# A change to a kernel

A Trainium2 kernel in Tile. Each change is traced through the code before it is run; then its result is given, and at the end why.

## The kernel

This version passes the check below. Parts that the changes do not touch are left out, as marked.

~~~python
import math
from contextlib import ExitStack, nullcontext
from types import SimpleNamespace
import numpy as np
import concourse.bass as bass
import concourse.tile as tile
from concourse import bass_isa, mybir
from concourse._compat import with_exitstack
from concourse.masks import make_identity
F32 = mybir.dt.float32
F32R = mybir.dt.float32r
BF16 = mybir.dt.bfloat16
# ... lines 13 to 17 left out
P = 128
NT = 16
NG = 4
GT = 4
GN = GT * P
UT = 2
UN = UT * P
S = 64
# ... lines 26 to 46 left out
def col(K, name, i=0):
    at = COL_AT[name] + i
    return K.cols[:, at : at + 1]
BANKS = {"s": 2, "t": 2, "c1": 1, "c2": 1, "g": 1, "n": 1}
def bank(K, tag, shape, dt=F32):
    if tag == "c":
        K.cturn = not K.cturn
        tag = "c2" if K.cturn else "c1"
    if tag == "1":
        tag = "c1"
    if tag == "2":
        tag = "c2"
    return K.ps.tile(shape, dt, tag=tag, name=f"{tag}_ps", bufs=BANKS[tag])
class Task:
    def __init__(self, steps):
        self.steps = steps
    def step(self):
        return next(self.steps, StopIteration) is not StopIteration
    def finish(self):
        while self.step():
            pass
def interleave(K, units, depth=2, lag=1, rate=1):
    units = iter(units)
    running, more, wait = [], True, 0
    while running or more:
        if more and wait <= 0 and len(running) < depth:
            unit = next(units, None)
            if unit is None:
                more = False
            else:
                running.append(unit)
# ... lines 78 to 80 left out
        for _ in range(rate):
            for tasks in (K.behind, K.beside):
                if tasks and not tasks[0].step():
                    tasks.pop(0)
class Later:
    def __init__(self, K):
        self.__dict__.update(K=K, nc=self, vector=self)
    def __setattr__(self, name, value):
        setattr(self.K, name, value)
    def __getattr__(self, name):
        K = self.__dict__["K"]
        if hasattr(K, name):
            return getattr(K, name)
        if not hasattr(K.nc.vector, name) or name in ENGINES:
            return getattr(K.nc, name)
        def call(*args, **kwargs):
            step = getattr(K.nc.vector, name)(*args, **kwargs)
            in_turn(K, [K.mark, step])
            return step
        return call
ENGINES = ("vector", "scalar", "gpsimd", "tensor", "sync")
def ln_moments(K, pool, xg, own=""):
# ... lines 103 to 105 left out
    mv = pool.tile([P, n, 2], F32, name=f"ln_mv{own}")
# ... lines 107 to 110 left out
def rsqrt(K, pool, v, name):
    out = pool.tile(list(v.shape), F32, name=name)
    K.nc.gpsimd.tensor_tensor(out, v, K.neghalf.to_broadcast(list(v.shape)), ALU.pow)
    return out
def ln_stats(K, pool, xg, own=""):
    mv = ln_moments(K, pool, xg, own)
    rs = pool.tile([P, xg.shape[1]], F32, name="ln_rs")
    K.nc.vector.tensor_scalar(rs, mv[:, :, 1], EPS, None, ALU.add)
    return mv, rsqrt(K, pool, rs, f"ln_rstd{own}")
# ... lines 120 to 123 left out
def ln_apply(K, out, xg, mv, rstd, after=None):
    for t in range(xg.shape[1]):
        step = K.nc.vector.tensor_scalar(
            out[:, t, :], xg[:, t, :], mv[:, t, 0:1], rstd[:, t : t + 1], ALU.subtract, ALU.mult
        )
        if after:
            in_turn(K, [after, step])
    return step
def normed(K, pool, xg, name, tag="", stats=None, after=None):
    mv, rstd = stats or ln_stats(K, pool, xg)
    xn = pool.tile(list(xg.shape), F32, name=name, tag=tag or name)
    K.normed = ln_apply(K, xn, xg, mv, rstd, after)
    return xn
def turned(K, src, tag, dt=F32):
    n = src.shape[1]
    ps = bank(K, tag, [P, n, P], dt)
    for t in range(n):
        K.nc.tensor.transpose(ps[:, t, :], src[:, t, :], K.identr if dt == F32R else K.ident)
    return ps.rearrange("p t k -> p (t k)")
def split(K, pool, src, name, engine=None, bufs=None, after=None):
# ... lines 144 to 150 stand in the diff
        K.mark = first
    K.split_end = (engine or nc.gpsimd).tensor_tensor(lo, src, hi.bitcast(F32), ALU.subtract)
    return hi, lo
def load_split(K, pool, name, shape, src, tmp, tag, after=None, minus=None):
    raw = tmp.tile(shape, F32, name=f"{name}_raw", tag=tag)
    for part, place in src(raw) if callable(src) else ((raw, src),):
        K.nc.sync.dma_start(part, place)
    if minus is not None:
        K.nc.scalar.mul(raw[:, minus, :], raw[:, minus, :], -1.0)
    return split(K, pool, raw, name, after=after)
def mm3(K, ps, w, x, start, stop):
    for i, (a, b) in enumerate(((0, 0), (1, 0), (0, 1))):
        step = K.nc.tensor.matmul(ps, w[a], x[b], start=start and i == 0, stop=stop and i == 2)
# ... lines 164 to 166 left out
def bias_row(K, pool, terms, name, tag="n"):
    nc = K.nc
    ps = bank(K, tag, [P, P])
    for i, (vec, mat) in enumerate(terms):
        nc.tensor.matmul(
            ps, vec.to_broadcast([P, P]), mat, start=(i == 0), stop=(i == len(terms) - 1)
# ... lines 173 to 176 left out
def top2(K, pool, lg, below, name):
# ... lines 178 to 181 left out
    for i in range(2):
# ... lines 183 to 185 left out
        nc.vector.tensor_tensor(s, lg, m.unsqueeze(2).to_broadcast(full), ALU.is_equal)
        nc.vector.tensor_tensor(s, s, K.rank.unsqueeze(1).to_broadcast(full), ALU.mult)
# ... lines 188 to 190 left out
        nc.vector.tensor_tensor(hot, s, ms.unsqueeze(2).to_broadcast(full), ALU.is_equal)
# ... lines 192 to 195 left out
        hots.append(hot)
        tops.append(m)
    return hots, tops
def constants(K, pool):
    nc = K.nc
    K.ident = pool.tile([P, P], F32, name="ident")
    make_identity(nc, K.ident)
    K.identb = pool.tile([P, P], BF16, name="identb")
    nc.vector.tensor_copy(K.identb, K.ident)
    K.pair_mask = pool.tile([P, GT, P], BF16, name="pair_mask")
# ... lines 206 to 208 left out
    K.neghalf = pool.tile([P, 1], F32, name="neghalf")
    nc.vector.memset(K.neghalf, -0.5)
def later_constants(K, pool):
    nc = K.nc
    K.identr = pool.tile([P, P], F32R, name="identr")
    nc.vector.tensor_copy(K.identr, K.ident)
    K.half = pool.tile([P, NCOL], F32, name="half_cols")
    in_turn(K, [K.lat0, nc.vector.tensor_scalar(K.half, K.cols, 0.5, None, ALU.mult)])
    K.rank = pool.tile([P, 8], F32, name="rank")
    for e in range(8):
        nc.vector.memset(K.rank[:, e : e + 1], float(8 - e))
# ... lines 220 to 223 left out
def l0_products(K, out, left, right, hf, tags=("s", "t"), after=None):
    ps = [bank(K, tag, [P, 4, P]) for tag in tags]
    for j in range(4):
        for r in range(2):
            rows = slice(r * S, (r + 1) * S)
            step = K.nc.tensor.matmul(ps[r][:, j, :], left[rows, 4 * hf + j, :], right[rows, 4 * hf + j, :], start=True, stop=True)
            if after is not None:
# ... lines 231 to 236 stand in the diff
        tc.tile_pool(name="l0x_w", bufs=1, reuse_waits="tile") as wp,
        tc.tile_pool(name="l0x_g", bufs=2, reuse_waits="tile") as gp,
        tc.tile_pool(name="l0x_t", bufs=L0_BUFS, reuse_waits="tile") as tp,
    ):
        C = SimpleNamespace(gp=gp, tp=tp, tok={}, keys={}, G={})
        C.A = tuple(wp.tile([P, 16, P], F32R, name=f"A_{n}") for n in ("hi", "lo"))
        C.N = wp.tile([P, 16, P], F32, name="N")
        with tc.tile_pool(name="first", bufs=1, side="right", reuse_waits="tile") as first:
            l0_load(K, C, 0)
            keep_warm(K, bank(K, "1", [P, 512]), WARM_START)
            w = {n: first.tile([P, 8, P], F32, name=n) for n in ("WqT", "WkT", "WvT", "Wo")}
            from_dram = {n: ins[f"L0_xattn_{n}"].rearrange("(c p) d -> p c d", p=P) for n in w}
            half = [slice(4 * hf, 4 * hf + 4) for hf in range(2)]
            gains = wp.tile([P, 2, P], F32, name="gains")
            K.kv_gamma, K.kv_beta = gains[:, 0, :], gains[:, 1, :]
            for hf in range(2):
                nc.sync.dma_start(w["WqT"][:, half[hf], :], from_dram["WqT"][:, half[hf], :])
                nc.scalar.dma_start(w["WkT"][:, half[hf], :], from_dram["WkT"][:, half[hf], :])
                if hf == 0:
                    nc.sync.dma_start(gains, ins["gains"])
            l0_load(K, C, 1)
            K.cols = K.load(K.const, "cols", [P, NCOL], ins["cols"])
            nc.sync.dma_start(w["WvT"], from_dram["WvT"])
            nc.scalar.dma_start(w["Wo"], from_dram["Wo"])
            heads = lambda t, hf, r: t.rearrange("p (c r) d -> p r c d", r=2)[:, r, half[hf], :]
            def take_A(ps, hf, r):
                hi, lo = (heads(a, hf, r) for a in C.A)
# ... lines 264 to 272 stand in the diff
            with tc.issue_after(K.projected.ins):
                for hf in range(2):
                    l0_products(K, lambda ps, hf, r: nc.scalar.copy(heads(C.N, hf, r), ps), w["WvT"], w["Wo"], hf, N_TAGS)
        mid_begin(K)
        units = [(q, t, hf, b) for q in range(8) for t in range(2) for hf in range(2) for b in range(2)]
        interleave(K, (Task(l0_unit(K, C, *u)) for u in units), L0_DEPTH, L0_LAG, L0_RATE)
def l0_load(K, C, q):
# ... lines 280 to 288 stand in the diff
    with K.tc.issue_after(K.lat0.ins) if q == 1 else nullcontext():
        mv = ln_moments(K, gp, tok)
    rs = gp.tile([P, GT], F32, name="ln_rs")
    nc.vector.tensor_scalar(rs[0:S, :], mv[0:S, :, 1], EPS, None, ALU.add)
    nc.vector.tensor_scalar(rs[S:P, :], mv[S:P, :, 1], 1.0 + EPS, EPS * EPS, ALU.mult, ALU.add)
    ln_apply(K, tok, tok, mv, rsqrt(K, gp, rs, "ln_rstd"))
    full = [P, GT, P]
    engine = nc.vector if q == 0 else nc.gpsimd
    engine.tensor_tensor(tok, tok, K.kv_gamma.unsqueeze(1).to_broadcast(full), ALU.mult)
    engine.tensor_tensor(tok, tok, K.kv_beta.unsqueeze(1).to_broadcast(full), ALU.add)
    kvT = gp.tile(full, F32, name="kvT", bufs=3)
    ps = bank(K, "1", full)
    for b in range(GT):
        turn = nc.tensor.transpose(ps[:, b, :], tok[:, b, :], K.ident)
    nc.scalar.copy(kvT, ps)
    latp = split(K, gp, kvT[:, :, S : 2 * S], "latT", nc.vector)
    if q == 0:
        K.turn0, K.lat0 = turn, K.split_end
    tokp = split(K, gp, tok, "tokp", bufs=3)
    C.keys[q] = (kvT, latp, tokp)
def l0_project(K, C, q, n, tag="g"):
    nc = K.nc
    if n == 0:
        C.G[q] = C.gp.tile([P, 4, 16, S], F32, name="G")
    ps = bank(K, tag, [P, 2, 4, S])
    for i in range(2):
        step = mm3(K, ps[:, i, :, :], both(C.A, lambda a: a[:, 2 * n + i, :]), C.keys[q][1], True, True)
    if n == 3:
        K.projected = step
    nc.scalar.copy(C.G[q][:, :, 2 * n : 2 * n + 2, :], ps.rearrange("p h b s -> p b h s"))
def l0_unit(K, C, q, t, hf, b):
    nc, tp = K.nc, C.tp
    n = 4 * t + 2 * hf + b
# ... lines 322 to 324 left out
    if n == 0 and q + 2 < 8:
        l0_load(K, C, q + 2)
        if q == 0:
            for g in range(NG):
                x = K.x[g] = K.const.tile([P, GT, P], F32, name=f"x{g}")
                in_turn(K, [K.tok_step, K.nc.sync.dma_start(x, K.tokens(K.ins["x"], g))])
    if n == 2 and q + 2 < 8:
        l0_inputs(K, C, q + 2)
    if (hf, b) == (0, 0):
        C.Ct = C.gp.tile([P, 16, P], F32, name="Ct", bufs=1)
    Ct = C.Ct
    ps = bank(K, "s", [P, 4, P])
    for j in range(4):
        h = 8 * hf + 2 * j
        nc.tensor.matmul(ps[:, j, :], G[:, bb, h : h + 2, :].rearrange("p h s -> p (h s)"), kvT[:, bb, :], start=True, stop=True)
    nm = tp.tile([P, 4], F32, name="nm")
    K.mark = nc.vector.tensor_reduce(nm, ps, AX.X, ALU.max, negate=True)
    e = tp.tile([P, 4, P], F32, name="e")
    rs = tp.tile([P, 4], F32, name="rs")
    if n % L0_EVERY:
        nc.vector.tensor_tensor(e, ps, nm.unsqueeze(2).to_broadcast([P, 4, P]), ALU.add)
# ... lines 346 to 354 left out
    nc.gpsimd.tensor_tensor(e, e, rs.unsqueeze(2).to_broadcast([P, 4, P]), ALU.mult)
    yield
    ps = bank(K, "t", [P, 4, P])
    for j in range(4):
        nc.tensor.transpose(ps[:, j, :], e[:, j, :], K.ident)
    hi = tp.tile([P, 4, P], F32R, name="pT_hi", bufs=2)
    lo = tp.tile([P, 4, P], F32R, name="pT_lo", bufs=2)
    nc.scalar.copy(hi, ps)
    nc.vector.tensor_tensor(lo, ps, hi.bitcast(F32), ALU.subtract)
    yield
    ps = bank(K, "1", [P, 8, S])
    mm3(K, ps.rearrange("p h s -> p (h s)"), both(tokp, lambda x: x[:, bb, :]), both((hi, lo), lambda x: x.rearrange("p j k -> p (j k)")), True, True)
    nc.scalar.copy(Ct[:, 8 * hf : 8 * hf + 8, b * S : (b + 1) * S], ps)
    if (hf, b) == (1, 1):
        x = K.x[q // 2][:, (q % 2) * 2 + t, :]
        ps = bank(K, "g", [P, P])
        for h in range(16):
            nc.tensor.matmul(ps, Ct[:, h, :], C.N[:, h, :], start=(h == 0), stop=(h == 15))
        nc.vector.tensor_tensor(x, ps, x, ALU.add)
# ... lines 374 to 391 stand in the diff
    q = K.load(gp, "b", [P, 4, P], K.ins["L0_ffn_fc2_q"].rearrange("(c p) d -> p c d", p=P), I32)
    s = K.load(gp, "c", [P, 4, P], K.ins["L0_ffn_fc2_scales"].partition_broadcast(P))
    K.w2 = wp.tile([P, 4, P], F32, name="w2")
    nc.vector.tensor_scalar(K.w2, q, -128.0, 0.25, ALU.add, ALU.mult)
    nc.gpsimd.tensor_tensor(K.w2, K.w2, s, ALU.mult)
    K.b2 = bias_row(K, wp, [(col(K, "L0_ffn_fc2_bias"), K.ident)], "b2")
    nc.vector.tensor_scalar(K.b2, K.b2, 0.5, None, ALU.mult)
    yield
    all3 = gp.tile([P, 3, P], F32, name="w3", tag="d")
    w = {n: all3[:, i, :] for i, n in enumerate(("Wq", "Wk", "Wv"))}
    for n, t in w.items():
        nc.sync.dma_start(t, K.ins[f"L1_xattn_{n}"])
    K.Wo1 = K.load(wp, "Wo1", [P, P], K.ins["L1_xattn_Wo"])
    scale = 1.0 / math.sqrt(128.0)
    K.A1 = wp.tile([P, P], F32, name="A1")
    K.c1 = wp.tile([P, 1], F32, name="c1")
    ps = bank(K, "n", [P, 3, P])
    nc.tensor.matmul(ps[:, 0, :], w["Wq"], w["Wk"], start=True, stop=True)
    nc.tensor.matmul(ps[:, 1, :], w["Wv"], K.Wo1, start=True, stop=True)
    nc.tensor.matmul(ps[:, 2, 0:1], w["Wk"], col(K, "L1_xattn_bq"), start=True, stop=True)
    nc.vector.tensor_scalar(K.A1, ps[:, 0, :], scale, None, ALU.mult)
    K.N1 = wp.tile([P, P], F32, name="N1")
    nc.vector.tensor_copy(K.N1, ps[:, 1, :])
    nc.vector.tensor_scalar(K.c1, ps[:, 2, 0:1], scale, None, ALU.mult)
# ... lines 416 to 422 stand in the diff
    full = [P, GT, P]
    def tile(tag, shape=full, dt=F32, bufs=None):
        return gp.tile(shape, dt, tag=tag, name=tag, bufs=bufs)
    ctx = tile("ctx")
    nc.sync.dma_start(ctx, K.tokens(K.ins["ctx_1024"], g))
    ps = turned(K, ctx, "n")
    K.ctxT[g] = K.const.tile([P, GN], F32, name=f"ctxT{g}")
    nc.scalar.copy(K.ctxT[g], ps)
# ... lines 431 to 435 left out
    ps = turned(K, h, "n")
    hT = tile("b", [P, GN])
    hi, lo = tile("c", [P, GN], F32R), tile("d", [P, GN], F32R)
    nc.scalar.activation(hi, ps, AF.Identity, bias=col(K, "L0_ffn_ln_beta"), scale=col(K, "L0_ffn_ln_gamma"))
# ... lines 440 to 446 left out
    nc.gpsimd.tensor_tensor(xn, xn, K.b2.unsqueeze(1).to_broadcast(full), ALU.add)
# ... lines 448 to 450 left out
        ps = bank(K, W1_TAGS[c % len(W1_TAGS)], [P, GN])
# ... lines 452 to 454 left out
        nc.scalar.activation(th, ps, AF.Tanh, bias=half_col(K, "L0_ffn_fc1_bias", c), scale=half_col(K, "L0_ffn_fc1_scales", c))
# ... lines 456 to 458 left out
    ps = bank(K, "n", full)
# ... lines 460 to 465 left out
    ps = turned(K, qn, "n")
    qT = tile("b", [P, GN])
    nc.scalar.copy(qT, ps)
    yield
    ps = bank(K, "n", [P, GN])
    nc.tensor.matmul(ps, K.A1, qT, start=True, stop=True)
    G = tile("c", [P, GN])
    nc.scalar.activation(G, ps, AF.Identity, bias=K.c1)
    nc.gpsimd.tensor_tensor(xg, xg, K.bo1.unsqueeze(1).to_broadcast(full), ALU.add)
    yield
    ps = bank(K, "n", full)
# ... lines 477 to 480 left out
    ps = bank(K, "n", full)
    nc.tensor.matmul(ps, K.identb, K.pair_mask, start=True, stop=False)
# ... lines 483 to 486 left out
    nc.vector.tensor_reduce(nm, ps, AX.X, ALU.max, negate=True)
# ... lines 488 to 493 left out
    ps = turned(K, e, "n")
    pT = tile("a", [P, GN])
    nc.scalar.copy(pT, ps)
    yield
    ps = bank(K, "n", [P, GN])
# ... lines 499 to 502 left out
    nc.scalar.copy(CT, ps)
    yield
    ps = bank(K, "n", full)
# ... lines 506 to 511 left out
    K.beside.append(Task(l1_ffn_router(K, gp, g)))
def l1_ffn_weights(K, pool, tmp):
    nc, ins = K.nc, K.ins
    K.rt = tmp.tile([P, GT, P], F32R, name="rt")
    nc.gpsimd.memset(K.rt.bitcast(F32), 0.0)
    nc.gpsimd.tensor_copy(K.rt, K.rt.bitcast(F32))
    K.w_r1 = K.load(K.moe_r, "w_r1", [P, 32], ins["L1_ffn_w_r1"])
    K.w_r2 = K.load(K.moe_r, "w_r2", [P, 32], ins["L1_ffn_w_r2"])
    K.w_h2 = K.load(pool, "w_h2", [P, 4], ins["L1_ffn_w_h2"])
    K.w_h1 = pool.tile([P, P], F32, name="w_h1")
    for i in range(4):
        nc.sync.dma_start(K.w_h1[:, 32 * i : 32 * i + 32], ins["L1_ffn_w_h1"])
    K.sw = pool.tile([P, 1], F32, name="sw")
    nc.scalar.activation(K.sw, half_col(K, "L1_ffn_shared_weight"), AF.Tanh)
    nc.vector.tensor_scalar(K.sw, K.sw, 0.5, 0.5, ALU.mult, ALU.add)
    K.rw = pool.tile([P, 1], F32, name="rw")
    nc.vector.tensor_scalar(K.rw, K.sw, -0.5, 0.5, ALU.mult, ALU.add)
    at = COL_AT["L1_ffn_b_r2"]
    K.br2 = bias_row(K, K.moe_r, [(K.cols[:, at : at + 1], K.ident)], "br2")
    yield
    K.w1p = load_split(K, K.moe_1, "w1e", [P, 2, 512], K.chunks(ins["L1_ffn_expert_w1"]), tmp, "y", minus=1)
    yield
    halves = [slice(r * S, (r + 1) * S) for r in range(2)]
    K.ws1p = load_split(
        K, K.moe_1, "ws1", [P, 2, P], lambda raw: [(raw[:, :, half], K.chunks(ins["L1_ffn_w_s1"])) for half in halves],
        tmp, "b", minus=1,
    )
    K.ws2p = load_split(K, pool, "ws2", [P, 384], lambda raw: [(raw[half, :], ins["L1_ffn_w_s2"]) for half in halves], tmp, "c")
    at = COL_AT["L1_ffn_b_s1"]
    K.bs1 = pool.tile([P, 1], F32, name="bs1")
    for half in halves:
        nc.sync.dma_start(K.bs1[half, :], ins["cols"][0:S, at : at + 1])
    K.wf1 = K.load(pool, "wf1", [P, 256], ins["L1_ffn_w_f1"])
    yield
    hi = K.b2p = pool.tile([P, 2, 384], F32R, name="b2r_hi")
    nc.gpsimd.memset(hi.bitcast(F32), 0.0)
    nc.scalar.copy(hi, hi.bitcast(F32))
# ... lines 549 to 555 stand in the diff
    nc.scalar.copy(K.selp, K.selp.bitcast(F32))
    sel = ins["sel"].rearrange("p (c n) -> p c n", n=P)
    for i, tag in enumerate(("b", "c")):
        chunks = slice(i * 3, (i + 1) * 3)
# ... lines 560 to 567 stand in the diff
    raw = K.load(tmp, "d", [P, 2, P], K.chunks(ins["L1_ffn_w_f2"]))
    K.wf2 = pool.tile([P, 2, P], F32, name="wf2")
    nc.gpsimd.tensor_tensor(K.wf2, raw, row.unsqueeze(1).to_broadcast([P, 2, P]), ALU.mult)
    yield
    K.bf2 = pool.tile([P, 1], F32, name="bf2")
    nc.vector.tensor_tensor(K.bf2, col(K, "L1_ffn_b_f2"), half_col(K, "L1_ffn_integration_weight"), ALU.mult)
    K.w2p = load_split(K, K.moe_2, "w2e", [P, 4, 384], K.chunks(ins["L1_ffn_expert_w2"]), tmp, "y")
# ... lines 575 to 578 left out
HSPLIT = lambda nc: nc.scalar.copy
# ... lines 580 to 598 left out
def half_col(K, name, i=0):
    at = COL_AT[name] + i
    return K.half[:, at : at + 1]
def l1_ffn(K, ctx):
    nc, tc = K.nc, K.tc
    with ExitStack() as stack:
        mp = [stack.enter_context(tc.tile_pool(name=f"l1f_m{i}", bufs=1, reuse_waits="tile")) for i in range(MASK_BUFS)]
        C = SimpleNamespace(mp=mp)
        units = [Task(l1_ffn_unit(K, C, g, u)) for g in range(NG) for u in range(GT // UT)]
        tail = K.behind.pop()
        while K.behind:
            K.behind.pop(0).finish()
        for unit in units[:MASK_BUFS]:
            unit.step()
        behind = [Task(l1_ffn_behind(K, ctx, tail))]
        with (
            tc.tile_pool(name="l1f_p", bufs=G_BUFS, reuse_waits="tile") as C.pp,
            tc.tile_pool(name="l1f_g", bufs=2, reuse_waits="tile") as C.gp,
            tc.tile_pool(name="l1f_t", bufs=T_BUFS, reuse_waits="tile") as C.ep,
            tc.tile_pool(name="l1f_hh", bufs=1, reuse_waits="tile") as C.hh,
            tc.tile_pool(name="l1f_mh", bufs=MH_BUFS, reuse_waits="tile") as C.mh,
            tc.tile_pool(name="l1f_h", bufs=2, reuse_waits="tile") as C.h,
            tc.tile_pool(name="l1f_ml", bufs=MH_BUFS, reuse_waits="tile") as C.ml,
        ):
            K.behind.extend(behind)
            interleave(K, units, L1F_DEPTH, L1F_LAG, L1F_RATE)
            for task in behind:
                task.finish()
            K.behind.clear()
def l1_ffn_behind(K, ctx, tail):
    yield from tail.steps
# ... lines 630 to 634 left out
    yield from range(PREP_AT)
    later = Later(K)
    yield from heads_weights(later, prep)
    early = ctx.enter_context(K.tc.tile_pool(name="early", bufs=1, side="right", reuse_waits="tile"))
    tp = ctx.enter_context(K.tc.tile_pool(name="early_t", bufs=1, side="right", reuse_waits="tile"))
    for g in EARLY_CTX:
        yield from heads_context(later if E_LATER else K, early, tp, g, E_TAGS[g])
    K.turned0 = queries(K, tp, 0, 0, ("ctx_hi", "ctx_lo"))
# ... lines 643 to 646 left out
def l1_ffn_router(K, sp, g):
    nc = K.nc
    full = [P, GT, 8]
    tag = ROUTER_TAGS[g == NG - 1]
    xn = normed(K, sp, K.x[g], "xn")
    ps = turned(K, xn, tag)
    xT = K.route.tile([P, GN], F32, name=f"xT{g}")
    nc.scalar.copy(xT, ps)
    yield
    K.xT[g] = xT
    ps = bank(K, tag, [P, P])
# ... lines 658 to 660 left out
    nc.scalar.activation(hr, ps, AF.Gelu, bias=col(K, "L1_ffn_b_r1"))
    yield
    ps = bank(K, tag, full)
    nc.tensor.matmul(ps, hr, K.w_r2, start=True, stop=True)
    lg = sp.tile(full, F32, name="lg")
    nc.vector.tensor_tensor(lg, ps, K.br2[:, 0:8].unsqueeze(1).to_broadcast(full), ALU.add)
# ... lines 667 to 676 left out
        hi = rt[:, :, 64 * k + 8]
# ... lines 678 to 680 left out
    ps = turned(K, rt, tag, F32R)
    rT = K.route.tile([P, GN], F32R, name=f"rT{g}")
    nc.vector.tensor_copy(rT, ps)
    K.rT[g] = rT
def l1_ffn_unit(K, C, g, u):
    nc = K.nc
    tags = EARLY_TAGS if g * (GT // UT) + u < MASK_BUFS else LATE_TAGS
    turn = iter(range(5))
    tok = slice(u * UN, (u + 1) * UN)
    xT = K.xT[g][:, tok]
    rT = K.rT[g][:, tok]
    slot = MASK_BUFS - 1 - (g * (GT // UT) + u) % MASK_BUFS
    mask = C.mp[slot].tile([P, 4, 2, UN], FP8, name="mask")
    cw = C.mp[slot].tile([P, 2, UN], F32, name="cw")
    for c in range(4):
        ps = bank(K, tags[next(turn) % len(tags)], [P, 2, UN])
        for k in range(2):
            nc.tensor.matmul(ps[:, k, :], K.selp[:, 4 * k + c, :], rT, start=True, stop=True)
        nc.scalar.activation(mask[:, c, :, :], ps, AF.Copy, saturate=False)
    ps = bank(K, tags[next(turn) % len(tags)], [P, 2, UN])
    for k in range(2):
        nc.tensor.matmul(ps[:, k, :], K.selp[:, 8 + k, :], rT, start=True, stop=True)
    nc.scalar.copy(cw, ps)
    yield
    gp, ep = C.gp, C.ep
# ... lines 706 to 708 left out
    for it in range(2):
# ... lines 710 to 712 left out
        for c in range(0, 4, 2):
# ... lines 714 to 724 left out
            nc.vector.tensor_tensor(m, h.unsqueeze(2).to_broadcast(full), mask[:, c : c + 2, :, :], ALU.mult)
            HSPLIT(nc)(hi, m)
            nc.vector.tensor_tensor(lo, m, hi.bitcast(F32), ALU.subtract)
            mh.append((hi, lo))
        ps = bank(K, "s", [P, UN])
        for k, part in enumerate(parts):
            mm3(K, ps, both(K.ws1p, lambda w: w[:, k, :]), part, k == 0, k == len(parts) - 1)
        nc.scalar.activation(hs, ps, AF.Gelu, bias=K.bs1)
# ... lines 733 to 737 left out
        be = ep.tile([P, 3, UN], F32, name="be", bufs=T_BUFS)
        ta = ep.tile([P, 3, UN], F32, name="ta", bufs=T_BUFS) if it else None
        def slots(o):
            ps = bank(K, "c", [P, 2, UN])
            cols = slice(o * P, (o + 1) * P)
            for n, (hi, lo) in enumerate(mh):
                for part, x in ((0, hi), (1, hi), (0, lo)):
                    for i in range(2):
                        first, last = (n, i) == (0, 0) and part == 0 and x is hi, (n, i) == (1, 1) and x is lo
                        nc.tensor.matmul(ps, K.w2p[part][:, 2 * n + i, cols], x[:, i, :, :], start=first, stop=last)
                        if first:
# ... lines 749 to 754 left out
        def tanh(out, ps, own, o):
            nc.scalar.activation(out[:, 1:3, :], ps, AF.Tanh, scale=0.5)
            nc.scalar.activation(out[:, 0, :], own, AF.Tanh, bias=half_col(K, "L1_ffn_b_s2", o), scale=0.5)
        own = bank(K, "g", [P, 2, UN])
        for i in range(2):
            shared(own[:, i, :], 1 + i)
        ps = slots(1)
        step = [nc.scalar.activation(be[:, 1:3, :], ps, AF.Softplus)]
        with K.tc.high_priority():
            step.append(nc.scalar.activation(be[:, 0, :], own[:, 0, :], AF.Softplus, bias=col(K, "L1_ffn_b_s2", 1)))
            back = gp.tile([1, 1], F32, name="back")
            step.append(nc.scalar.activation(back, K.sw[0:1, :], AF.Gelu))
        in_turn(K, step)
# ... lines 768 to 770 left out
        tanh(tg, slots(2), own[:, 1, :], 2)
        if it:
            nc.vector.tensor_scalar(tg[:, 0, :], tg[:, 0, :], 1.0, K.sw, ALU.add, ALU.mult)
            nc.vector.scalar_tensor_tensor(tg[:, 1:3, :], tg[:, 1:3, :], 1.0, cw, ALU.add, ALU.mult)
            own = bank(K, "g", [P, UN])
            shared(own, 0)
            tanh(ta, slots(0), own, 0)
        if Y2:
            yield
        step = gp.tile([P, UN], F32, name="step", bufs=STEP_BUFS)
# ... lines 781 to 806 left out
        ps = bank(K, "t", [P, UN])
        nc.tensor.matmul(ps, K.w_h1, xnext, start=True, stop=True)
        ht = gp.tile([P, UN], F32, name="ht")
        nc.scalar.activation(ht, ps, AF.Gelu, bias=col(K, "L1_ffn_b_h1"))
        ps = bank(K, "t", [P, 2, UN])
# ... lines 812 to 816 left out
        ps = bank(K, "t", [P, UN])
        nc.tensor.matmul(ps, K.w_h2[:, 0:1].to_broadcast([P, P]), ht, start=True, stop=True)
        halt = gp.tile([P, UN], F32, name="halt")
        nc.scalar.activation(halt, ps, AF.Tanh, bias=half_col(K, "L1_ffn_b_h2"), scale=0.5)
        nc.vector.tensor_scalar(halt, halt, 1.0, None, ALU.add)
        ps = bank(K, "t", [P, UN])
# ... lines 823 to 831 left out
    ps = bank(K, "t", [P, UT, P])
    for t in range(UT):
        nc.tensor.transpose(ps[:, t, :], xiT[:, t * P : (t + 1) * P], K.ident)
    nc.vector.tensor_tensor(xg, ps, xg, ALU.add)
    if u == GT // UT - 1:
        K.l2ln[g] = ln_stats(K, K.const, K.x[g], g)
# ... lines 838 to 849 left out
FFN_TAGS = "t"
L3_RATE = 2
FFN_TURN = "g"
AHEAD = (2, 2)
# ... lines 854 to 861 stand in the diff
    masks = []
    for name in ("causal", "outside"):
        t = pool.tile([P, S], F32, name=name)
        nc.gpsimd.memset(t, 0.0)
        masks.append(t)
# ... lines 867 to 878 left out
    K.masks = []
    for t, name in zip(masks, ("causal8", "outside8")):
        m = pool.tile([P, 8, S], BF16, name=name)
        nc.vector.tensor_copy(m, t.unsqueeze(1).to_broadcast([P, 8, S]))
        K.masks.append(m)
    K.head = pool.tile([P, 8], F32, name="head")
# ... lines 885 to 895 left out
    K.parity = pool.tile([P, 2], F32, name="parity")
# ... lines 897 to 899 left out
def heads_weights(K, pool):
# ... lines 901 to 904 left out
    K.hw = w
    twice = [w[i]["Wk"].rearrange("p (n f) -> p n f", n=2).unsqueeze(2).to_broadcast([P, 2, 2, S]) for i in range(2)]
    K.wkp = [pool.tile([P, 2, 2, S], F32, name=f"wk{i}") for i in range(2)]
    for i in range(2):
        nc.gpsimd.tensor_copy(K.wkp[i], twice[i])
    K.wvp = [pool.tile([P, 2, P], F32R, name=f"wv_{n}") for n in ("hi", "lo")]
# ... lines 911 to 914 left out
    K.hbo = [
        bias_row(K, pool, [(col(K, f"{b}_xattn_bv"), w[i]["Wo"]), (col(K, f"{b}_xattn_bo"), K.ident)], f"hbo{i}")
# ... lines 917 to 919 left out
    K.hbq = pool.tile([P, 2, 2], F32, name="hbq")
    for i, b in enumerate(HEAD_BLOCKS):
        at = COL_AT[f"{b}_bq2"]
        nc.vector.tensor_scalar(K.hbq[:, i, :], K.cols[:, at : at + 2], 1.0 / math.sqrt(8.0), None, ALU.mult)
def heads_room(K, pool):
    K.hq = [pool.tile([P, 2, GT, 2, S], F32, name=f"hq{i}") for i in range(2)]
    for t in K.hq:
        K.nc.gpsimd.memset(t, 0.0)
def heads_keys(K, pool, i, g, tags):
    nc = K.nc
    kT = pool.tile([P, 2, GT, S], F32, name=f"hk{i}{g}")
    for half in range(2):
        ps = bank(K, tags[half], [P, GT, 2, S])
        w = K.wkp[i][:, half, :, :].rearrange("p r f -> p (r f)")
        step = nc.tensor.matmul(ps.rearrange("p t b s -> p (t b s)"), w, K.ctxT[g], start=True, stop=True)
        if i:
            in_turn(K, [K.l2_last, step])
            K.l2_last = step
        for b in range(2):
            rows = slice(b * S, (b + 1) * S)
            bias = col(K, f"{HEAD_BLOCKS[i]}_bk2", half)[rows, :]
            if i and b in KEY_DVE:
                nc.vector.tensor_scalar(kT[rows, half, :, :], ps[rows, :, b, :], bias, None, ALU.add)
            else:
                nc.scalar.activation(kT[rows, half, :, :], ps[rows, :, b, :], AF.Identity, bias=bias)
    K.hk[i][g] = kT
def heads_context(K, pool, tp, g, tags):
# ... lines 947 to 954 left out
    for b in range(0, 2 * GT, 2):
        if b % GT == 0:
            full = [P, GT, 2, S]
            ctx = K.ctxT[g].rearrange("p (b s) -> p b s", s=S)[:, b : b + GT, :].unsqueeze(2).to_broadcast(full)
            hi = tp.tile(full, F32R, name="ctx_hi", bufs=1)
            lo = tp.tile(full, F32R, name="ctx_lo", bufs=1)
            nc.scalar.copy(hi, ctx)
            nc.vector.tensor_tensor(lo, ctx, hi.bitcast(F32), ALU.subtract)
        ps = bank(K, tags[2], [P, 2, 2, P])
# ... lines 964 to 966 left out
        nc.vector.tensor_tensor(
            hv[:, b : b + 2, :, :, :, 0:8].rearrange("p b n j r d -> p (b n j) r d"),
            ps.rearrange("p b n (j r d) -> p (b n j) r d", r=2, d=8),
            K.parity.unsqueeze(1).unsqueeze(3).to_broadcast([P, 32, 2, 8]), ALU.mult,
        )
        yield
def heads_pools(K, stack, i, side):
    b = HEAD_BLOCKS[i]
    return SimpleNamespace(**{
        n: stack.enter_context(K.tc.tile_pool(name=f"{b}_{n}", bufs=bufs, side=at, reuse_waits="tile"))
        for n, bufs, at in (("op", 2, "left"), ("gp", 2, "left"), ("ep", EP[i], side), ("pp", PP[i], side))
    }, kp=K.kp)
def heads_xattn(K, i, after, pools):
    C = SimpleNamespace(i=i, w=K.hw[i], after=after, **vars(pools))
    C.inputs = [Task(heads_inputs(K, C, g)) for g in range(NG)]
    interleave(K, (Task(heads_tile(K, C, g, t)) for g in range(NG) for t in range(GT)), DEPTH[i], HX_LAG, L3_RATE if i else HX_RATE)
def queries(K, pool, i, g, tags=("hqn", "hqnT")):
    qn = normed(K, pool, K.x[g], "hqn", tag=tags[0], stats=None if i else K.l2ln[g], after=K.queried if g and not i else None)
    ps = turned(K, qn, QN[i])
    qnT = pool.tile([P, GT, 2, S], F32, name="hqnT", tag=tags[1])
    K.nc.scalar.copy(qnT, ps.rearrange("p (t b s) -> p t b s", b=2, s=S))
    return qnT
def heads_inputs(K, C, g):
    nc, gp, w = K.nc, C.gp, C.w
    first = (C.i, g) == (0, 0)
    qnT = K.turned0 if first else queries(K, gp, C.i, g)
# ... lines 993 to 996 left out
    if C.i == 0 and g not in EARLY_CTX:
        yield from heads_context(K, K.late_v, gp, g, CTX_TAGS)
# ... lines 999 to 1001 left out
    for b in range(2):
        rows = slice(b * S, (b + 1) * S)
        for half in range(2):
            step = nc.tensor.matmul(ps[rows, half, :, :], w["Wq"][:, half * S : (half + 1) * S], qnT[:, :, b, :], start=True, stop=True)
    if first:
        keep_warm(K, bank(K, "g", [P, 512]), 16, step)
# ... lines 1008 to 1012 left out
def heads_tile(K, C, g, t):
# ... lines 1014 to 1017 left out
    if (C.i, g, t) == (0, 1, 0):
        K.behind.append(Task(K.l2w))
    if t == AHEAD[C.i] and g + 1 < NG:
        K.behind.insert(0, C.inputs[g + 1])
# ... lines 1022 to 1024 left out
    step = nc.gpsimd.tensor_tensor(
        kb, K.hk[C.i][g][:, :, t, :].unsqueeze(2).to_broadcast(full),
        K.head.unsqueeze(1).unsqueeze(3).to_broadcast(full), ALU.mult,
    )
    if C.i:
        in_turn(K, [K.l2bo_step, step])
# ... lines 1031 to 1034 left out
    for half in range(2):
# ... lines 1036 to 1039 left out
        nc.vector.tensor_reduce(nm[:, heads], ps, AX.X, ALU.max, negate=True)
        nc.vector.tensor_tensor(e[:, heads, :], ps, nm[:, heads].unsqueeze(2).to_broadcast([P, 8, S]), ALU.add)
    nc.scalar.activation(e, e, AF.Exp)
    yield
# ... lines 1044 to 1055 stand in the diff
    for j in (4, 5, 6, 7, 0, 1, 2, 3):
        for b in range(2):
            values = nc.tensor.matmul(
                po[b * S : (b + 1) * S, j, :, :].rearrange("p r d -> p (r d)"),
# ... lines 1060 to 1066 left out
    nc.vector.tensor_tensor(
        o[:, t, :].rearrange("p (h d) -> p h d", d=8), flat[:, :, 0:8],
        rs.unsqueeze(2).to_broadcast([P, 16, 8]), ALU.mult,
    )
    ends = LAST_ENDS[C.i] if g == NG - 1 else (GT,)
    if t + 1 not in ends:
        return
    n = t + 1 - max((end for end in ends if end <= t), default=0)
# ... lines 1075 to 1081 stand in the diff
    nc.scalar.copy(oT, ps)
    step = nc.gpsimd.tensor_tensor(xg, xg, K.hbo[C.i].unsqueeze(1).to_broadcast([P, n, P]), ALU.add)
    if C.i == 0 and g < NG - 1:
        in_turn(K, [K.kb_step, step])
# ... lines 1086 to 1090 left out
    C.after(g, tiles)
def scales(K, pool, amax, n, top, name):
    nc = K.nc
    nc.vector.tensor_scalar(amax, amax, 1e-8, None, ALU.max)
    sc = pool.tile([P, n], F32, name=f"{name}_sc")
    nc.vector.reciprocal(sc, amax)
    nc.vector.tensor_scalar(sc, sc, float(top), None, ALU.mult)
# ... lines 1098 to 1109 stand in the diff
def codes(K, chunks, scale):
    nc = K.nc
    steps = []
    for i in range(0, len(chunks), 2):
        pair = chunks[i : i + 2]
        if scale is None:
# ... lines 1116 to 1120 left out
def load_table(K, pool, func, src):
    out = pool.tile([1, 1], F32, name="table")
    K.nc.scalar.activation(out, src[0:1, 0:1], func)
def keep_warm(K, ps, n, after=None):
    cols = ps.shape[-1]
    moving = K.pair_mask.rearrange("p t k -> p (t k)")
    for _ in range(n):
        step = K.nc.tensor.matmul(ps, K.identb, moving[:, :cols], start=True, stop=True)
        if after is not None:
            in_turn(K, [after, step])
        after = step
    return after
def in_turn(K, steps):
    for a, b in zip(steps, steps[1:]):
        order = mybir.DependencyInfo(mybir.DependencyClass.NoSync, mybir.DependencyReason.DATA)
        K.tc.add_manual_dep(b.ins, a.ins.name, order, reason="order of issue")
def l2_ffn_weights(K, wp):
    nc = K.nc
    W_inT = K.load(wp, "W_inT", [P, 4, P], K.chunks(K.ins["L2_ffn_W_in"]))
    W_out = K.W_out = K.load(wp, "W_out", [P, 4, P], K.chunks(K.ins["L2_ffn_W_out"]))
    for t, name in ((W_inT, "wi"), (W_out, "wo")):
        yield
        amax = wp.tile([P, 4], F32, name=f"{name}_amax")
        nc.vector.tensor_reduce(amax, t, AX.X, ALU.max, apply_absolute_value=True)
        sc, inv = scales(K, wp, amax, 4, 127, name)
        for c in range(4):
            codes(K, [t[:, c, :]], sc[:, c : c + 1])
            if t is W_out:
                nc.vector.tensor_scalar(t[:, c, :], t[:, c, :], inv[:, c : c + 1], None, ALU.mult)
        if t is W_inT:
            K.wi_inv = inv
    yield
    K.w_in = wp.tile([P, 512], BF16, name="w_in")
    nc.vector.tensor_copy(K.w_in, turned(K, W_inT, "n"))
    K.l2bo = bias_row(K, wp, [(col(K, "L2_ffn_b_out"), K.ident)], "l2_bo")
def l2_ffn_inputs(K, g, tiles):
    nc, gp = K.nc, K.l2xp
    if tiles.start == 0:
        K.l2x[g] = gp.tile([P, GT, P], F32, name=f"l2_xn{g}")
    xg, xn = K.x[g][:, tiles, :], K.l2x[g][:, tiles, :]
    ln_apply(K, xn, xg, *ln_stats(K, gp, xg))
    at = 2 * g + tiles.start // 2
    nc.vector.tensor_reduce(K.l2am[:, at : at + 1], xn, AX.XY, ALU.max, apply_absolute_value=True)
# ... lines 1164 to 1167 left out
CODES_LATE = (2, 3)
W3_AT = 3
ODD_ACT = 1
AM_SPLIT = 1
# ... lines 1172 to 1178 stand in the diff
    load_table(K, wp, AF.Gelu, sc)
    both_inv = wp.tile([P, 4], F32, name="both_inv")
    nc.vector.tensor_scalar(both_inv, K.wi_inv, inv, None, ALU.mult)
    am = wp.tile([P, 4 * NG], F32, name="h_am")
    nc.vector.memset(am, 0.0)
    K.l2h = []
    steps = codes(K, [K.l2x[g] for g in range(NG)], sc)
    in_turn(K, steps)
    K.l2codes = steps[0]
    for g in range(NG):
# ... lines 1189 to 1192 left out
        nc.scalar.copy(hi, ps)
        nc.vector.tensor_tensor(lo, ps, hi, ALU.subtract)
        h = wp.tile([P, 4, GN], F32, name=f"l2_h{g}", tag=f"l2_h{g}")
        for c in range(4):
            ps = bank(K, ("s", "c")[c % 2], [P, GN])
            for i, part in enumerate((hi, lo)):
                K.l2_last = nc.tensor.matmul(ps, K.w_in[:, c * P : (c + 1) * P], part, start=(i == 0), stop=(i == 1))
            nc.scalar.activation(h[:, c, :], ps, AF.Gelu, bias=col(K, "L2_ffn_b_in", c), scale=both_inv[:, c : c + 1])
            n = 1 if g == NG - 1 and c > AM_SPLIT else 2
# ... lines 1202 to 1208 stand in the diff
    for g, h in enumerate(K.l2h):
        K.l2h[g] = tiles = [h[:, :, t * P : (t + 1) * P] for t in range(GT)]
        if g not in L2_SCALAR:
            for x in tiles[2:]:
                if ODD_ACT:
                    nc.scalar.activation(x, x, AF.Copy, scale=sc)
            steps += codes(K, tiles[:2], sc)
            steps += codes(K, tiles[2:], None if ODD_ACT else sc)
        else:
            for x in tiles:
                nc.scalar.activation(x, x, AF.Copy, scale=sc)
            if g not in CODES_LATE:
                steps += codes(K, tiles, None)
    in_turn(K, steps)
def l2_ffn_output(K, g, tag):
    nc, h = K.nc, K.l2h[g]
    if g in CODES_LATE:
        steps = codes(K, h, None)
        in_turn(K, [K.l3_first] + steps)
# ... lines 1228 to 1232 left out
    for t in range(0, GT, OUT_TILES):
        tiles = slice(t, t + OUT_TILES)
        nc.vector.scalar_tensor_tensor(K.x[g][:, tiles, :], ps[:, tiles, :], K.l2inv, K.x[g][:, tiles, :], ALU.mult, ALU.add)
    yield
def l3_ffn_weights(K, pool, tmp):
    parts = []
    for name, n, src in (("gate", 8, "L3_ffn_gate_w"), ("W3", 1024, "L3_ffn_weight")):
        hi, lo = (pool.tile([P, n], F32R, name=f"{name}_{part}") for part in ("hi", "lo"))
        raw = tmp.tile([P, n], F32, name=f"{name}_raw")
        K.nc.sync.dma_start(raw, K.ins[src])
        in_turn(K, [K.normed, K.nc.vector.tensor_copy(hi, raw)])
        K.nc.gpsimd.tensor_tensor(lo, raw, hi.bitcast(F32), ALU.subtract)
        parts.append((hi, lo))
    K.gate, K.W3 = parts
def l3_ffn(K, gp, tp, g, tiles, tags):
    nc = K.nc
    n = tiles.stop - tiles.start
    full = [P, n, 8]
    xg = K.x[g][:, tiles, :]
# ... lines 1252 to 1255 left out
    for t in range(n):
        turn = nc.tensor.transpose(ps[:, t, :], xn[:, t, :], K.ident)
    ps = ps.rearrange("p t k -> p (t k)")
    xT = tuple(gp.tile([P, GN], F32R, name=f"l3_xT_{part}")[:, : n * P] for part in ("hi", "lo"))
    nc.scalar.copy(xT[0], ps)
# ... lines 1261 to 1267 stand in the diff
    for t in range(n):
        mm3(K, ps[:, t, :], tokens(t), K.gate, True, True)
    lg = gp.tile([P, GT, 8], F32, name="l3_lgs")[:, :n, :]
    nc.vector.tensor_copy(lg, ps)
# ... lines 1272 to 1278 left out
    nc.vector.tensor_tensor(hot2, hot2, e2.unsqueeze(2).to_broadcast(full), ALU.mult)
    nc.vector.tensor_tensor(hot1, hot1, hot2, ALU.add)
    nc.vector.tensor_tensor(hot1, hot1, den.unsqueeze(2).to_broadcast(full), ALU.mult)
    yield
    for t in range(n):
        x = xg[:, t, :]
        y = tp.tile([P, 8, P], F32, name="l3_y")
        for half in range(2):
# ... lines 1287 to 1293 left out
            elif g == NG - 1:
                for e in range(4):
                    nc.vector.scalar_tensor_tensor(x, ps[:, e, :], weights[:, e : e + 1], x, ALU.mult, ALU.add)
            else:
                nc.vector.tensor_tensor(y[:, 4:8, :], ps, weights.unsqueeze(2).to_broadcast([P, 4, P]), ALU.mult)
            yield
        adder = nc.gpsimd if g < NG - 1 else nc.vector
        if g < NG - 1:
# ... lines 1302 to 1305 left out
    nc.sync.dma_start(K.tokens(K.out, g)[:, tiles, :], xg)
@with_exitstack
def fused_kernel(ctx: ExitStack, tc: tile.TileContext, ins: dict, out: bass.AP):
    nc = tc.nc
    K = SimpleNamespace(nc=nc, tc=tc, ins=ins, out=out, behind=[], beside=[], cturn=0)
    const = K.const = ctx.enter_context(tc.tile_pool(name="const", bufs=1))
    K.ps = ctx.enter_context(tc.tile_pool(name="ps", bufs=1, space=bass.MemoryType.PSUM))
    def load(pool, name, shape, src, dt=F32, queue=None):
        t = pool.tile(shape, dt, name=name, tag=name)
        (queue or nc.sync).dma_start(t, src)
# ... lines 1316 to 1319 left out
    K.x = [None] * NG
    K.l2ln = [None] * NG
    K.ctxT = [None] * NG
    K.hv = [None] * NG
    K.hk = [[None] * NG, [None] * NG]
    K.moe_stack = ExitStack()
    K.route, K.moe_1, K.moe_2, K.moe_3, K.moe_r = (
        K.moe_stack.enter_context(tc.tile_pool(name=n, bufs=1, reuse_waits="tile")) for n in ("route", "moe_1", "moe_2", "moe_3", "moe_r")
    )
    K.xT, K.rT = {}, {}
    constants(K, const)
# ... lines 1331 to 1333 left out
    with ExitStack() as inner:
        late, late_k, K.late_v, x_pool = (
            inner.enter_context(tc.tile_pool(name=n, bufs=1, reuse_waits="tile")) for n in ("late", "late_k", "late_v", "l2_x")
# ... lines 1337 to 1341 left out
        K.l2am = x_pool.tile([P, 2 * NG], F32, name="x_am")
        nc.gpsimd.memset(K.l2am, 0.0)
        K.kp = ctx.enter_context(tc.tile_pool(name="kp", bufs=KB_BUFS, side="right", reuse_waits="tile"))
        wp = ctx.enter_context(tc.tile_pool(name="l3f_w", bufs=1, side="right", reuse_waits="tile"))
        with ExitStack() as stack:
            l2_pools = heads_pools(K, stack, 0, "right")
            K.l3w = wp, stack.enter_context(tc.tile_pool(name="l3f_raw", bufs=1, reuse_waits="tile"))
            heads_xattn(K, 0, lambda g, tiles: l2_ffn_inputs(K, g, tiles), l2_pools)
            for task in K.behind:
                task.finish()
            K.behind.clear()
# ... lines 1353 to 1355 left out
        with tc.tile_pool(name="l2f", bufs=2, reuse_waits="tile") as gp:
# ... lines 1357 to 1360 left out
            for g in range(KEYS_FIRST, NG):
                keys(g)
        Task(l2_ffn_output(K, 0, "t")).finish()
        K.behind.extend(Task(l2_ffn_output(K, g, "t")) for g in range(1, NG))
        ffn = []
        def after(g, tiles):
            if not ffn:
                for task in K.behind:
                    task.finish()
                l2_stack.close()
                for n in ("l3f", "l3f_t"):
                    ffn.append(ctx.enter_context(tc.tile_pool(name=n, bufs=2, side="right", reuse_waits="tile")))
            K.behind.append(Task(l3_ffn(K, *ffn, g, tiles, LAST_TAGS if tiles.stop == GT and g == NG - 1 else FFN_TAGS)))
        heads_xattn(K, 1, after, head_pools)
        for task in K.behind:
            task.finish()
def _arranged(inputs):
# ... lines 1378 to 1381 left out
    rows = []
    for name, n in COLS:
# ... lines 1384 to 1390 left out
        rows.append(full.reshape(n, P))
    out = {"cols": np.concatenate(rows).T}
# ... lines 1393 to 1395 left out
    for rows, n in ((slice(0, S), "ln1"), (slice(S, P), "ln2")):
        out["gains"][rows, 0], out["gains"][rows, 1] = a[f"L0_xattn_{n}_g"], a[f"L0_xattn_{n}_b"]
# ... lines 1398 to 1443 left out
~~~

## The check

Each version is built for the chip and then run in the instruction-level simulator with its race detector on. The run must end, and the outputs must be finite and agree with the reference within bounds. A version can fail by a data race, a semaphore race, a deadlock, NaN or inf, wrong values, a read of memory that it has not written, or a refusal by the build. The simulator fills memory that was never written with NaN and refuses most reads of bytes that still belong to an earlier tile. Tile gives a tile its slot at its first write; tiles of one tag take their slots in the order in which the code first writes them, while other ready work may be reordered; a deadlock over slots is found when the kernel is built. The race detector takes semaphore waits and drains, with what follows from them, as order. Queue order serves between TensorE's matmuls and transposes, except in the row-tile case below; on another engine it does not order a compute instruction's write after an earlier compute instruction's read, whatever the distance. It also counts as data races, when nothing orders them, two engines on one PSUM bank and 32-partition quadrant, reads included; two matmuls from different row tiles of one tiling mode into one bank and quadrant; and two Pool instructions in which different Q7 cores both read or both write the same 16 partitions, the cores being counted from each operand's start partition. A wait on an engine's compute instruction covers its earlier compute instructions. Most reads of SBUF or PSUM bytes last written under another tensor's name are refused, padding included.

## Change 1, to the kernel above

~~~diff
--- before.py
+++ after.py
@@ -144,7 +144,7 @@
     nc = K.nc
     hi = pool.tile(list(src.shape), F32R, name=f"{name}_hi", bufs=bufs)
     lo = pool.tile(list(src.shape), F32R, name=f"{name}_lo", bufs=bufs)
-    first = nc.vector.tensor_copy(hi, src)
+    first = nc.scalar.copy(hi, src) if isinstance(K, Later) else nc.vector.tensor_copy(hi, src)
     if after:
         in_turn(K, [after, first])
     if not isinstance(K, Later):
@@ -231,6 +231,7 @@
                 in_turn(K, [after, step])
     for r in range(2):
         out(ps[r], hf, r)
+    return step
 def l0_xattn(K):
     nc, tc, ins = K.nc, K.tc, K.ins
     with (
@@ -264,9 +265,12 @@
                 scale = 1.0 / math.sqrt(64.0)
                 nc.scalar.activation(hi, ps, AF.Copy, scale=scale)
                 nc.vector.scalar_tensor_tensor(lo, ps, scale, hi.bitcast(F32), ALU.mult, ALU.subtract)
+            step = l0_products(K, take_A, w["WqT"], w["WkT"], 0)
+            keep_warm(K, bank(K, "g", [P, 512]), 6, step)
             l0_inputs(K, C, 0)
             for hf in range(2):
-                l0_products(K, take_A, w["WqT"], w["WkT"], hf, after=K.turn0 if hf else None)
+                if hf:
+                    l0_products(K, take_A, w["WqT"], w["WkT"], hf, after=K.turn0)
                 for n in range(4 * hf, 4 * hf + 4):
                     l0_project(K, C, 0, n, "gn"[n % 2])
             l0_inputs(K, C, 1)
@@ -280,9 +284,7 @@
     tok = C.tok[q] = C.gp.tile([P, GT, P], F32, name="kv_tok")
     for rows, name, queue in ((slice(0, S), "ctx_1024", K.nc.sync), (slice(S, P), "x", K.nc.scalar)):
         batches = K.ins[name].rearrange("(b s) d -> s b d", s=S)
-        step = queue.dma_start(tok[rows, :, :], batches[:, GT * q : GT * (q + 1), :])
-        if queue is K.nc.sync:
-            K.tok_step = step
+        K.tok_step = (queue if q != 2 else K.nc.sync).dma_start(tok[rows, :, :], batches[:, GT * q : GT * (q + 1), :])
 def l0_inputs(K, C, q):
     nc, gp = K.nc, C.gp
     tok = C.tok[q]
@@ -374,18 +376,19 @@
         if q % 2 == 1 and t == 1:
             K.behind.append(Task(mid_group(K, q // 2)))
 L0_EVERY = 11
-MOE_AT = 28
+MID_AT = 40
+MOE_AT = 14
 L0_RATE = 3
 def mid_begin(K):
     nc, tc = K.nc, K.tc
     K.mid = ExitStack()
     wp = K.midw = K.mid.enter_context(tc.tile_pool(name="mid_w", bufs=1, side="right", reuse_waits="tile"))
     K.midp = K.mid.enter_context(tc.tile_pool(name="mid", bufs=1, side="right", reuse_waits="tile"))
-    K.behind.append(Task(mid_weights(K, wp, K.midp)))
+    K.behind.append(Task(mid_weights(Later(K), wp, K.midp)))
 def mid_weights(K, wp, gp):
     nc = K.nc
-    later_constants(K, K.const)
-    yield
+    later_constants(K.K, K.const)
+    yield from range(MID_AT)
     q = K.load(gp, "a", [P, 512], K.ins["L0_ffn_fc1_q"], I32)
     K.w1 = wp.tile([P, 512], F32R, name="w1")
     nc.vector.tensor_scalar(K.w1, q, -128.0, None, ALU.add)
@@ -416,7 +419,7 @@
     yield
     K.bo1 = bias_row(K, wp, [(col(K, "L1_xattn_bv"), K.Wo1), (col(K, "L1_xattn_bo"), K.ident)], "bo1")
     yield from range(MOE_AT)
-    yield from l1_ffn_weights(Later(K), K.moe_3, gp)
+    yield from l1_ffn_weights(K, K.moe_3, gp)
 def mid_group(K, g):
     nc, gp = K.nc, K.midp
     xg = K.x[g]
@@ -549,7 +552,7 @@
     raw = K.load(tmp, "a", [P, 384], ins["b2r"])
     for k, own in enumerate(halves):
         low = slice(64 * k + 32, 64 * k + 64)
-        nc.vector.tensor_copy(hi[own, k, :], raw[own, :])
+        nc.scalar.copy(hi[own, k, :], raw[own, :])
         nc.vector.tensor_tensor(hi[low, k, :], raw[low, :], hi[low, k, :].bitcast(F32), ALU.subtract)
     K.selp = K.moe_1.tile([P, 10, P], F32R, name="selp")
     nc.gpsimd.memset(K.selp.bitcast(F32), 0.0)
@@ -560,8 +563,8 @@
         raw = K.load(tmp, tag, [P, 3, P], sel[:, chunks, :])
         n = 3 if i == 0 else 1
         for k, own in enumerate(halves):
-            nc.vector.tensor_copy(K.selp[own, 4 * k + 3 * i : 4 * k + 3 * i + n, :], raw[own, :n, :])
-    nc.vector.tensor_copy(K.selp[:, 8:10, :], raw[:, 1:3, :])
+            nc.scalar.copy(K.selp[own, 4 * k + 3 * i : 4 * k + 3 * i + n, :], raw[own, :n, :])
+    nc.scalar.copy(K.selp[:, 8:10, :], raw[:, 1:3, :])
     yield
     row = bias_row(K, pool, [(col(K, "L1_ffn_integration_weight"), K.ident)], "iw")
     nc.vector.tensor_scalar(row, row, 0.5, None, ALU.mult)
@@ -854,8 +857,9 @@
 LAST_ENDS = ((2, 4), (2, 4))
 LAST_TAGS = "scgt"
 HEAD_BLOCKS = ("L2", "L3")
-WARM = ((0, 0, 0, 0), (0, 0, 2, 4))
+WARM = {(0, 3, 2): 2, (0, 3, 3): 4, (1, 0, 0): 3, (1, 0, 1): 3, (1, 3, 2): 2, (1, 3, 3): 4}
 WARM_END = 2
+WARM_TURN = {(1, 2, 2): 6}
 WARM_START = 8
 def heads_constants(K, pool):
     nc = K.nc
@@ -1044,12 +1048,14 @@
     pT = C.pp.tile([P, 8, P], F32, name="hpT")
     for n in range(2):
         ps = bank(K, TURN[C.i], [P, 4, P])
+        if n == 0:
+            keep_warm(K, ps.rearrange("p j k -> p (j k)"), WARM_TURN.get((C.i, g, t), 0))
         for j in range(4):
             h = n * 8 + 2 * j
             turn = nc.tensor.transpose(ps[:, j, :], e[:, h : h + 2, :].rearrange("p h k -> p (h k)"), K.ident)
         nc.scalar.copy(pT[:, n * 4 : n * 4 + 4, :], ps)
     yield
-    warm = WARM[C.i][t] if g == NG - 1 else 0
+    warm = WARM.get((C.i, g, t), 0)
     if warm:
         keep_warm(K, bank(K, "s", [P, 512]), warm, turn)
     po = bank(K, AV[C.i][t % len(AV[C.i])], [P, 8, 2, 9])
@@ -1075,7 +1081,7 @@
     yield
     tiles = slice(t + 1 - n, t + 1)
     xg = K.x[g][:, tiles, :]
-    if warm and t == GT - 1:
+    if warm and (g, t) == (NG - 1, GT - 1):
         keep_warm(K, bank(K, "s", [P, 512]), WARM_END, values)
     ps = turned(K, o[:, tiles, :], QN[C.i])
     oT = C.op.tile([P, GN], F32, name="hoT")[:, : n * P]
@@ -1098,12 +1104,14 @@
     inv = pool.tile([P, n], F32, name=f"{name}_inv")
     nc.vector.reciprocal(inv, sc)
     return sc, inv
-def global_amax(K, pool, per_group, name):
+def global_amax(K, pool, per_group, name, warm=0):
     nc = K.nc
     one = pool.tile([P, 1], F32, name=f"{name}_one")
     nc.vector.tensor_reduce(one, per_group, AX.X, ALU.max)
     ps = bank(K, "g", [P, P])
-    nc.tensor.matmul(ps, one.to_broadcast([P, P]), K.ident, start=True, stop=True)
+    step = nc.tensor.matmul(ps, one.to_broadcast([P, P]), K.ident, start=True, stop=True)
+    if warm:
+        keep_warm(K, bank(K, "s", [P, 512]), warm, step)
     out = pool.tile([P, 1], F32, name=f"{name}_all")
     nc.vector.tensor_reduce(out, ps, AX.X, ALU.max)
     return out
@@ -1172,7 +1180,7 @@
 OUT_TILES = 2
 def l2_ffn_hidden(K, gp):
     nc, wp = K.nc, K.l2p
-    amax = global_amax(K, wp, K.l2am, "x")
+    amax = global_amax(K, wp, K.l2am, "x", 12)
     for xg in K.x:
         K.l2bo_step = nc.gpsimd.tensor_tensor(xg, xg, K.l2bo.unsqueeze(1).to_broadcast([P, GT, P]), ALU.add)
     sc, inv = scales(K, wp, amax, 1, 32767, "x")
@@ -1202,7 +1210,7 @@
             if n == 1 or c % 2:
                 nc.vector.tensor_reduce(am[:, 4 * g + c : 4 * g + c + 1], h[:, c + 1 - n : c + 1, :], AX.XY, ALU.max, apply_absolute_value=True)
         K.l2h.append(h)
-    amax = global_amax(K, wp, am, "h")
+    amax = global_amax(K, wp, am, "h", 5)
     sc, K.l2inv = scales(K, wp, amax, 1, 32767, "h")
     load_table(K, wp, AF.Exp, amax)
     steps = []
@@ -1261,7 +1269,7 @@
     nc.vector.tensor_tensor(xT[1], ps, xT[0].bitcast(F32), ALU.subtract)
     yield
     ps = bank(K, FFN_TURN if g < NG - 2 else QN[1], [P, 512])
-    if tiles.stop == GT and g >= NG - 2:
+    if tiles.stop == GT and g >= 1:
         keep_warm(K, ps[:, 64:512], 3, turn)
     ps = ps[:, : n * 8].rearrange("p (t e) -> p t e", e=8)
     tokens = lambda t: both(xT, lambda x: x[:, t * P : (t + 1) * P])
~~~

### Trace

1. Hunks in order.
 - `split`: `hi` is written by ScalarE when `K` is a `Later`.
 - `l0_products` returns its last matmul.
 - `l0_xattn`: products for hf 0 move ahead of `l0_inputs(K, C, 0)`, and six warm matmuls go into bank "g".
 - `l0_load`: `tok_step` is set for every DMA; q 2 loads both halves from the sync queue.
 - `mid_begin`/`mid_weights`: `Later(K)` is passed, with `MID_AT` 40 and `MOE_AT` 14; `l1_ffn_weights` takes `K`.
 - `b2p` and `selp` copies go to ScalarE.
 - `WARM` becomes a dict; `WARM_TURN` puts warm matmuls in the bank of the turned scores; the end test names (g, t).
 - `global_amax` gets 12 or 5 warm matmuls in tag "s".
 - `l3_ffn` warms from g 1 on.

2. `split`. For a `Later`, `nc = K.nc` is the `Later` itself. `nc.scalar` reaches `__getattr__`; the name is in `ENGINES`, so `K.nc.scalar` comes back, and `.copy(hi, src)` runs on the real engine. fp32 SBUF into F32R SBUF is what `nc.scalar.copy(hi, ps)` and `nc.scalar.copy(hi, hi.bitcast(F32))` already produce. The remainder `lo = src - hi` is computed from the hi actually stored, so the pair still sums to src. `K.mark = first` stays under `if not isinstance(K, Later)`, so `K.mark` never becomes a ScalarE instruction. Could `after` now make an edge between engines? The printed `Later` calls in `l1_ffn_weights` give none; the loads inside `heads_weights` (901 to 904) are left out.

3. `l0_xattn`. Does hf 0 run before its operands exist? `w["WqT"]` and `w["WkT"]` are DMA targets issued in the loop above; `C.A` is allocated above and `take_A` is defined just before the call. `take_A` needs nothing from `l0_inputs`. `after` is None, so `K.turn0` is not read before it is set; hf 1 reads it after `l0_inputs(K, C, 0)` set it at q 0. In the loop, hf 0 goes straight to `l0_project` n 0..3, which read `C.A` columns 2n, 2n+1 = 0..7. `heads` maps half 0 to c = 0..3 with r = 0, 1, hence heads 0..7. These are written. hf 1 writes 8..15 before n 4..7. All 16 heads are covered once.

4. The six warm matmuls. `bank(K, "g", [P, 512])` is 2 KiB, one bank. `K.identb` and `K.pair_mask` are written in `constants` (the mask's fill is left out, but `WARM_START` already reads it here). Chained edges run from the last product onward, all forwards. The next "g" tile is `l0_project` n 0, whose matmuls start with `start=True`; both writers are TensorE with full 128-row operands, so queue order serves. The row-tiled products write `ps[0]` and `ps[1]`, tags "s" and "t", not "g". The two row tiles therefore stay in separate banks. No reader of the warm tile exists. Closed.

5. `l0_load`. At q 2 both DMAs go on `nc.sync` and `tok_step` ends as the one for rows 64..127. The only printed use is `in_turn(K, [K.tok_step, K.nc.sync.dma_start(x, ...)])` at q 0, n 0, right after `l0_load(K, C, 2)`. Both ends are on sync, and the edge points forwards. The slot of `kv_tok` (bufs 2) is q 0's, whose last readers come from `l0_inputs(K, C, 0)`, traced earlier and not waiting on the new x loads. No cycle. The two halves write disjoint partitions.

6. `mid_weights` under `Later`. `K.K` is in `__dict__`, so `later_constants` receives the real object. `K.w1 = ...` goes through `__setattr__` to the real one, where `mid_group` reads it. `K.load`, `K.ins`, `K.cols`, `K.Wo1` resolve by `hasattr(K, name)`. `bank` sets `cturn` on the real one. `nc.vector.tensor_scalar` becomes `call`, which adds `[K.mark, step]`. Is `K.mark` set? `split` in `l0_inputs` sets it before `mid_begin`, and every unit renews it. The mark is always traced before the step, so the edge is forwards and on VectorE at both ends. `l1_ffn_weights(K, ...)` gets the same kind of object as `Later(K)` gave before.

7. Does the longer delay break a producer? `K.behind` is a FIFO: `tasks[0].step()`, three steps per round. The waits rise from 28 to 54, so weights end about nine rounds later. `mid_group` 0 is queued behind the weights whatever the delay, so it cannot read `K.w1` or `K.A1` too soon. Could the routers in `K.beside` be left unfinished when `l1_ffn` steps its first units, which read `K.xT[0]`? There are 64 units. With roughly one start per round there are about 64 rounds and 190 steps; the weights end near step 70, and group 0 some 12 to 15 steps after. Its router, in `beside`, is served with many rounds left. The depth and lag constants are left out, but smaller overlap only means more rounds. The delay leaves wide room.

8. `later_constants` still runs at the first step, so `K.identr`, `K.half` and `K.rank` precede their readers.

9. `b2p`. For k 0, `own` is partitions 0..63 and `low` 32..63; for k 1, 64..127 and 96..127. ScalarE writes `hi[own, k, :]`, then VectorE reads `hi[low]` and writes raw minus hi in place. The same tile is read and written on two engines, and Tile emits that wait from the access history. `selp`: i 0 writes chunks 4k..4k+2, i 1 writes 4k+3, then 8 and 9, after the Pool memset and the ScalarE pass. No SBUF operand leaves its partitions. Closed.

10. Heads. `WARM.get((0, 3, 2))` = 2 and `(0, 3, 3)` = 4, as `WARM[0][t]` would not have given: the old row 0 was all zeros, so these are new, beside (1, 0, 0) and (1, 0, 1). `turn` is bound in both transposes' loops first. The "s" tile (two slots) is written by TensorE only, later than the scores that feed `turn`. The next "s" tile comes later in code. Could `turn` wait on a later "s" tile? It reads `e`, made from earlier ones. At (3, 3), `warm` is 4, so `WARM_END` runs after `values`, which is bound by then.

11. `WARM_TURN` at (1, 2, 2): the view "p j k -> p (j k)" is 512 wide. Six matmuls write `ps`, then four fp32 transposes overwrite all four 128-column parts. Does a transpose add to the warm result? By the Trainium skill's PSUM page, a write without `first_mm` adds where the bit is set. Here the bank is one that earlier matmuls and transposes have left with set bits on every reuse, so correct transposes must already start afresh. Four starts in one bank clear only bits, not data. Where the count is 0 the loop has no trips. Closed.

12. `global_amax`: the warm tile is "s", the product is in "g", and `step` is its matmul. `out` reads "g" only. Forward edges again.

13. `l3_ffn` at g 1: `tiles` is 0:4, stop equals `GT`, bank "g". Warm writes columns 64..511 (448 wide); the logits use columns 0..31. Could a warm start clear bits between two terms of `mm3`? The warm matmuls depend on `turn` and come first in code, while `mm3` waits for `xT`, built after `turn` by ScalarE and VectorE. They are issued earlier.

14. Forecast. Nothing traced fails. The riskiest new access is the warm start in the logits bank at g 1; it closes on `keep_warm(K, ps[:, 64:512], 3, turn)` standing before `mm3`, which needs data made from that same `turn`. The remaining doubt lies in the hidden calls inside `heads_weights` and in a scheduler order not printed. A pass is expected.

Verdict before the run: it passes the check (chance of passing: 87 in 100).

### Result

The version passed the check. It also gave the right result on a Trainium2 chip.

## Why change 1 passed

A near version deadlocked:

~~~text
DeadlockException: Deadlock detected!
Tile kv_tok_336 (needed by I-337, InstDMACopy from kernel.py::286) is waiting for a slot of tag 'kv_tok' (without tag= or offset=, a tile's tag is its name) of pool 'l0x_g' (bufs=2); all of that tag's slots are held by kv_tok_104, kv_tok_126.
If the tiles on a line above must be live at the same time, raise bufs= for their tag or give some of them another tag.
  line 1449, in kernel: with tile.TileContext(nc, schedule_with_timeline_sim=True) as tc:
~~~

From that version to this one (the hunks that bear on the fault; one other is left out):

~~~diff
--- before.py
+++ after.py
@@ -266,9 +266,10 @@
                 nc.scalar.activation(hi, ps, AF.Copy, scale=scale)
                 nc.vector.scalar_tensor_tensor(lo, ps, scale, hi.bitcast(F32), ALU.mult, ALU.subtract)
+            step = l0_products(K, take_A, w["WqT"], w["WkT"], 0)
+            keep_warm(K, bank(K, "g", [P, 512]), 6, step)
             l0_inputs(K, C, 0)
             for hf in range(2):
-                step = l0_products(K, take_A, w["WqT"], w["WkT"], hf, after=K.turn0 if hf else None)
-                if hf == 0:
-                    in_turn(K, [keep_warm(K, bank(K, "1", [P, 512]), 6, step), K.turned0_first])
+                if hf:
+                    l0_products(K, take_A, w["WqT"], w["WkT"], hf, after=K.turn0)
                 for n in range(4 * hf, 4 * hf + 4):
                     l0_project(K, C, 0, n, "gn"[n % 2])
@@ -302,6 +303,4 @@
     for b in range(GT):
         turn = nc.tensor.transpose(ps[:, b, :], tok[:, b, :], K.ident)
-        if b == 0:
-            K.turned0_first = turn
     nc.scalar.copy(kvT, ps)
     latp = split(K, gp, kvT[:, :, S : 2 * S], "latT", nc.vector)
~~~

The easiest place to break is the warm run placed beside the first key transposes. Tag "c1" has one bank, and `l0_inputs` writes its transposes into `bank(K, "1", full)`.

The near version traced `l0_inputs(K, C, 0)` first, then warmed in another `bank(K, "1", [P, 512])`, and with `in_turn` made `K.turned0_first` wait for the last warm matmul. By the stated rule, tiles of one tag are first written in code order, so the warm tile needs the slot that the transposes' tile takes first and frees only after `nc.scalar.copy(kvT, ps)`. The first transpose waits for the warm run: a cycle.

The message names only the consequence. `kv_tok_104` and `kv_tok_126` hold both slots, likely q 0 and q 1; q 0's is read by the blocked transposes, so `kv_tok_336`, likely q 2, gets none.

This version moves the product and the warm run ahead of `l0_inputs(K, C, 0)`, warms in "g", and has no edge back to a transpose. The remaining edges run forward, from `step` through the warm chain. The next "g" tile belongs to `l0_project` n 0, later in code.

The rule comes from the check's text; the message supports it without naming the pair.

The trace in hindsight. The forecast was right. Step 4 decided it: bank "g", edges "all forwards". It did not ask what "c1" would have done. Step 7 is false in "The waits rise from 28 to 54": the replaced plain `yield` counts, so 29 to 54, which is 25 more steps, about eight rounds of three rather than "about nine".

Its "near step 70" is also high: the printed yields of the weights add up to 61, with four lines left out, which only widens the room.

Step 2 is false where it names `nc.scalar.copy(hi, ps)` as a copy from SBUF: `ps` is a PSUM tile, and only its other example, `nc.scalar.copy(hi, hi.bitcast(F32))`, reads SBUF. Step 7 also rested on left-out lag lines, step 2 on left-out `heads_weights` lines. Step 11 inferred that fp32 transposes start afresh, and step 13 took readiness for issue order in the logits bank; the right result in the simulator and on the chip settles both for this build only.

To carry over. When warm-up matmuls are ordered before an existing instruction, check that their PSUM tile does not come later in code under the same single-slot tag as the tile that instruction writes.
